# LayerNorm statistics on the vector engine in both phases: batched wait before aggregation and pre-clearing of the variance tile

A Trainium2 kernel in raw Bass, reviewed for correctness before it was run.

## The reference

~~~python
import numpy as np
import jax
import jax.numpy as jnp
def _softmax(x, axis=-1):
    return jax.nn.softmax(x, axis=axis)
def _gelu(x):
    return jax.nn.gelu(x, approximate=True)
def _silu(x):
    return jax.nn.silu(x)
def _sigmoid(x):
    return jax.nn.sigmoid(x)
def _layernorm(x, axis=-1, eps=1e-05):
    m = jnp.mean(x, axis=axis, keepdims=True)
    v = jnp.var(x, axis=axis, keepdims=True)
    return (x - m) / jnp.sqrt(v + eps)
def _scatter_add(tgt, idx, src, axis=0):
    return tgt.at[idx].add(src)
def _segment_sum(src, seg, n):
    return jax.ops.segment_sum(src, seg, n)
kernel_name = 'mk_decoder_preln_d1_seqx_r4_574ece'
def setup_inputs(seed: int=0):
    np.random.seed(seed)
    _w = jnp.asarray
    def _rec_inputs():
        import jax
        import jax.numpy as jnp
        _rk = jax.random.key(seed)
        x = 7.22e-05 + 1 * jax.random.normal(jax.random.fold_in(_rk, 1), (32, 100, 512), jnp.float32)
        _lenS = 100 - jax.random.randint(jax.random.fold_in(_rk, 7), (32,), 0, max(1, 100 // 4) + 1, jnp.int32)
        _lenS2 = 361 - jax.random.randint(jax.random.fold_in(_rk, 8), (32,), 0, max(1, 361 // 4) + 1, jnp.int32)
        _ctx_512P = jax.random.normal(jax.random.fold_in(_rk, 11), (32, 16, 128), jnp.float32)
        _ctx_512c = jax.random.dirichlet(jax.random.fold_in(_rk, 511), 0.3 * jnp.ones((16,), jnp.float32), (32, 361))
        _ctx_512t = jnp.einsum('bsk,bkd->bsd', _ctx_512c, _ctx_512P)
        _ctx_512t = _ctx_512t * jax.lax.rsqrt(jnp.mean(jnp.square(_ctx_512t)) + 1e-12) * 0.953939
        ctx_512 = -0.000514642 + 1.00011 * (_ctx_512t + 0.3 * jax.random.normal(jax.random.fold_in(_rk, 611), (32, 361, 128), jnp.float32))
        return (x, ctx_512)
    x, ctx_512 = _rec_inputs()
    def _L0_attn_setup():
        import jax, jax.numpy as jnp
        import numpy as np
        EPS = 1e-06
        def rms_norm(x, scale):
            x32 = x.astype(jnp.float32)
            mean2 = jnp.mean(jnp.square(x32), axis=-1, keepdims=True)
            return x32 * jax.lax.rsqrt(mean2 + EPS) * scale
        key = jax.random.key(seed)
        ks = jax.random.split(key, 7)
        B, S, E, H, D = (2, 512, 512, 16, 128)
        w_std = 1.0 / np.sqrt(E)
        x = jax.random.normal(ks[0], (B, S, E), jnp.float32)
        wq = jax.random.normal(ks[1], (E, H, D), jnp.float32) * w_std
        wk = jax.random.normal(ks[2], (E, H, D), jnp.float32) * w_std
        wv = jax.random.normal(ks[3], (E, H, D), jnp.float32) * w_std
        wo = jax.random.normal(ks[4], (H, D, E), jnp.float32) * (1.0 / np.sqrt(H * D))
        q_scale = jnp.ones((D,), jnp.float32)
        k_scale = jnp.ones((D,), jnp.float32)
        return {'x': x, 'wq': wq, 'wk': wk, 'wv': wv, 'wo': wo, 'q_scale': q_scale, 'k_scale': k_scale}
    _L0_attn_all = _L0_attn_setup()
    _L0_attn_in = {k: v for k, v in _L0_attn_all.items() if k in ('wq', 'wk', 'wv', 'wo', 'q_scale', 'k_scale')}
    del _L0_attn_all
    def _L0_xattn_setup():
        import jax, jax.numpy as jnp
        import numpy as np
        B, S, H, NH, L = (2, 512, 512, 16, 128)
        HD = H // NH
        key = jax.random.key(seed)
        k1, k2, k3, k4, k5 = jax.random.split(key, 5)
        scale = 0.02
        return {'q': jax.random.normal(k1, (B, S, H), dtype=jnp.float32), 'latent_kv': jax.random.normal(k2, (B, S, L), dtype=jnp.float32), 'Wq': jax.random.normal(k3, (H, H), dtype=jnp.float32) * scale, 'Wkv_expand': jax.random.normal(k4, (2 * H, L), dtype=jnp.float32) * scale, 'Wout': jax.random.normal(k5, (H, H), dtype=jnp.float32) * scale}
    _L0_xattn_all = _L0_xattn_setup()
    _L0_xattn_in = {k: v for k, v in _L0_xattn_all.items() if k in ('Wq', 'Wkv_expand', 'Wout')}
    del _L0_xattn_all
    def _L0_ffn_setup():
        import jax, jax.numpy as jnp
        import numpy as np
        B, S, D = (4, 512, 512)
        DFF = 1408
        E, K, R = (8, 2, 16)
        SCALING = 32.0 / 16.0
        key = jax.random.key(seed)
        ks = jax.random.split(key, 12)
        s = lambda k, shape, scale: jax.random.normal(k, shape, dtype=jnp.float32) * scale
        return {'x': s(ks[0], (B, S, D), 1.0), 'Wg': s(ks[1], (DFF, D), 0.02), 'Wu': s(ks[2], (DFF, D), 0.02), 'Wd': s(ks[3], (D, DFF), 0.02), 'Wr': s(ks[4], (E, D), 0.02), 'Ag': s(ks[5], (E, R, D), 0.02), 'Bg': s(ks[6], (E, DFF, R), 0.02), 'Au': s(ks[7], (E, R, D), 0.02), 'Bu': s(ks[8], (E, DFF, R), 0.02), 'Ad': s(ks[9], (E, R, DFF), 0.02), 'Bd': s(ks[10], (E, D, R), 0.02)}
    _L0_ffn_all = _L0_ffn_setup()
    _L0_ffn_in = {k: v for k, v in _L0_ffn_all.items() if k in ('Wg', 'Wu', 'Wd', 'Wr', 'Ag', 'Bg', 'Au', 'Bu', 'Ad', 'Bd')}
    del _L0_ffn_all
    return {'x': x, 'ctx_512': ctx_512, 'L0_attn_wq': _L0_attn_in['wq'], 'L0_attn_wk': _L0_attn_in['wk'], 'L0_attn_wv': _L0_attn_in['wv'], 'L0_attn_wo': _L0_attn_in['wo'], 'L0_attn_q_scale': _L0_attn_in['q_scale'], 'L0_attn_k_scale': _L0_attn_in['k_scale'], 'L0_xattn_Wq': _L0_xattn_in['Wq'], 'L0_xattn_Wkv_expand': _L0_xattn_in['Wkv_expand'], 'L0_xattn_Wout': _L0_xattn_in['Wout'], 'L0_ffn_Wg': _L0_ffn_in['Wg'], 'L0_ffn_Wu': _L0_ffn_in['Wu'], 'L0_ffn_Wd': _L0_ffn_in['Wd'], 'L0_ffn_Wr': _L0_ffn_in['Wr'], 'L0_ffn_Ag': _L0_ffn_in['Ag'], 'L0_ffn_Bg': _L0_ffn_in['Bg'], 'L0_ffn_Au': _L0_ffn_in['Au'], 'L0_ffn_Bu': _L0_ffn_in['Bu'], 'L0_ffn_Ad': _L0_ffn_in['Ad'], 'L0_ffn_Bd': _L0_ffn_in['Bd']}
def reference(x, ctx_512, L0_attn_wq, L0_attn_wk, L0_attn_wv, L0_attn_wo, L0_attn_q_scale, L0_attn_k_scale, L0_xattn_Wq, L0_xattn_Wkv_expand, L0_xattn_Wout, L0_ffn_Wg, L0_ffn_Wu, L0_ffn_Wd, L0_ffn_Wr, L0_ffn_Ag, L0_ffn_Bg, L0_ffn_Au, L0_ffn_Bu, L0_ffn_Ad, L0_ffn_Bd):
    import jax
    import jax.numpy as jnp
    def _L0_attn_ref(x, wq, wk, wv, wo, q_scale, k_scale):
        import jax, jax.numpy as jnp
        import numpy as np
        EPS = 1e-06
        def rms_norm(x, scale):
            x32 = x.astype(jnp.float32)
            mean2 = jnp.mean(jnp.square(x32), axis=-1, keepdims=True)
            return x32 * jax.lax.rsqrt(mean2 + EPS) * scale
        q = jnp.einsum('bse,ehd->bshd', x, wq)
        k = jnp.einsum('bse,ehd->bshd', x, wk)
        v = jnp.einsum('bse,ehd->bshd', x, wv)
        qn = rms_norm(q, q_scale)
        kn = rms_norm(k, k_scale)
        scores = jnp.einsum('bqhd,bkhd->bhqk', qn, kn)
        attn = jax.nn.softmax(scores, axis=-1)
        out = jnp.einsum('bhqk,bkhd->bqhd', attn, v)
        return jnp.einsum('bqhd,hde->bqe', out, wo)
    def _L0_xattn_ref(q, latent_kv, Wq, Wkv_expand, Wout):
        import jax, jax.numpy as jnp
        import numpy as np
        B, S, H, NH, L = (2, 512, 512, 16, 128)
        HD = H // NH
        b, sq, _ = q.shape
        sk = latent_kv.shape[1]
        qp = q @ Wq.T
        kv = latent_kv @ Wkv_expand.T
        k, v = jnp.split(kv, 2, axis=-1)
        qh = qp.reshape(b, sq, NH, HD).transpose(0, 2, 1, 3)
        kh = k.reshape(b, sk, NH, HD).transpose(0, 2, 1, 3)
        vh = v.reshape(b, sk, NH, HD).transpose(0, 2, 1, 3)
        inv_sqrt_d = 1.0 / jnp.sqrt(jnp.float32(HD))
        scores = jnp.einsum('bhqd,bhkd->bhqk', qh, kh) * inv_sqrt_d
        causal = jnp.tril(jnp.ones((sq, sk), dtype=bool))
        scores = jnp.where(causal, scores, jnp.finfo(scores.dtype).min)
        attn = jax.nn.softmax(scores, axis=-1)
        out = jnp.einsum('bhqk,bhkd->bhqd', attn, vh)
        out = out.transpose(0, 2, 1, 3).reshape(b, sq, H)
        return out @ Wout.T
    def _L0_ffn_ref(x, Wg, Wu, Wd, Wr, Ag, Bg, Au, Bu, Ad, Bd):
        import jax, jax.numpy as jnp
        import numpy as np
        B, S, D = (4, 512, 512)
        DFF = 1408
        E, K, R = (8, 2, 16)
        SCALING = 32.0 / 16.0
        b, s, d = x.shape
        xf = x.reshape(-1, d)
        gate_base = xf @ Wg.T
        up_base = xf @ Wu.T
        base_out = jax.nn.silu(gate_base) * up_base @ Wd.T
        router_logits = xf @ Wr.T
        probs = jax.nn.softmax(router_logits.astype(jnp.float32), axis=-1)
        topw, topi = jax.lax.top_k(probs, K)
        topw = topw.astype(x.dtype)
        expert_w = jnp.sum(jax.nn.one_hot(topi, E, dtype=x.dtype) * topw[..., None], axis=1)
        def expert_step(acc, params):
            Ag_e, Bg_e, Au_e, Bu_e, Ad_e, Bd_e, we = params
            g_lora = xf @ Ag_e.T @ Bg_e.T * SCALING
            u_lora = xf @ Au_e.T @ Bu_e.T * SCALING
            h = jax.nn.silu(gate_base + g_lora) * (up_base + u_lora)
            d_delta = h @ Ad_e.T @ Bd_e.T * SCALING
            return (acc + d_delta * we[:, None], None)
        acc0 = jnp.zeros_like(base_out)
        acc, _ = jax.lax.scan(expert_step, acc0, (Ag, Bg, Au, Bu, Ad, Bd, expert_w.T))
        return (base_out + acc).reshape(b, s, d)
    x = x + _L0_attn_ref(_layernorm(x, axis=-1), L0_attn_wq, L0_attn_wk, L0_attn_wv, L0_attn_wo, L0_attn_q_scale, L0_attn_k_scale)
    x = x + _L0_xattn_ref(_layernorm(x, axis=-1), ctx_512, L0_xattn_Wq, L0_xattn_Wkv_expand, L0_xattn_Wout)
    x = x + _L0_ffn_ref(_layernorm(x, axis=-1), L0_ffn_Wg, L0_ffn_Wu, L0_ffn_Wd, L0_ffn_Wr, L0_ffn_Ag, L0_ffn_Bg, L0_ffn_Au, L0_ffn_Bu, L0_ffn_Ad, L0_ffn_Bd)
    return x
_drawn_inputs = setup_inputs
def setup_inputs(seed=0):
    import zlib
    import numpy as np
    out = dict(_drawn_inputs(seed))
    spreads = {'L0_attn_q_scale': (1.0, 0.2), 'L0_attn_k_scale': (1.0, 0.2)}
    factors = {'L0_xattn_Wq': 8.0,
     'L0_ffn_Wr': 8.0,
     'L0_ffn_Ag': 8.0,
     'L0_ffn_Bg': 8.0,
     'L0_ffn_Au': 8.0,
     'L0_ffn_Bu': 8.0,
     'L0_ffn_Ad': 8.0,
     'L0_ffn_Bd': 8.0,
     'L0_ffn_Wd': 55.868}
    for name, (base, spread) in spreads.items():
        noise = np.random.default_rng([zlib.crc32(name.encode()), seed]).standard_normal(out[name].shape)
        drawn = base * np.exp(spread * noise) if base else spread * noise
        out[name] = jnp.asarray(drawn.astype(out[name].dtype))
    for name, factor in factors.items():
        out[name] = (out[name] * factor).astype(out[name].dtype)
    return out
~~~

## The kernel before

This version passed the check below.

Parts that the change does not touch are left out, as marked.

~~~python
from contextlib import ExitStack
import numpy as np
import concourse.bass as bass
from concourse import mybir
ALU = mybir.AluOpType
ACT = mybir.ActivationFunctionType
AX = mybir.AxisListType
F32 = mybir.dt.float32
F16 = mybir.dt.float16
BF16 = mybir.dt.bfloat16
P = 128
S = 100
E = 512
KC = E // P
H = 16
D = 128
HG = 4
NHG = H // HG
GB = 5
X_SCALE = 16.0
W_SCALE = 64.0
V_SCALE = 8.0
F = 1408
FC = F // P
NE = 8
R = 16
L = 128
CD = E // H
CV_SCALE = 32.0
H_SCALE = 8.0
LORA = 2.0
MEM = 53200
# ... lines 33 to 50 left out
def decoder_layer(nc, x, wq, wk, wv, wo, q_scale, k_scale, ctxT_in, cwq, cwkv_in, cwo, wg, wu, wd,
                  ag, au, ad, bg, bu, bd, wr, x1, out):
    NB = x.shape[0] // S
    FULL, REST = NB // GB, NB % GB
    NT, TM = tiles_of(GB)
    GS = GB * S
    with ExitStack() as ctx:
        def sb(name, shape, dt):
            return ctx.enter_context(nc.sbuf_tensor(name, shape, dt))
        def sem(name):
            return ctx.enter_context(nc.semaphore(name))
# ... lines 62 to 100 left out
        pT = cut([HG, S])
        bst = cut([NT, 6])
        mv = cut([NT, 2])
        var = cut([NT])
        rstd = cut([NT])
        ss = cut([2, 2 * HG])
# ... lines 107 to 159 left out
        ps = ctx.enter_context(nc.psum_tensor("ps", [P, 8, 512], F32))
        ps_qk, ps_T = ps[:, 0:2, :], ps[:, 2:4, :]
        ps_vw, ps_s, ps_pT, ps_o = (ps[:, b, :] for b in range(4, 8))
        names = ("ident0 ident half scales wld0 wld1 whi wlo qkl qks "
                 "xin xres bst mv var rstd xn lnT xhi xlo "
                 "qkp raw sq ss ms rr qkn qkT qTe kTe vp ve s mx sub exp den rden norm pTp pTe "
                 "o ohi olo w add x1")
        s = {n: sem("s_" + n) for n in names.split()}
        names = ("wld0 wld1 whi wlo wkv mask rank y ctx out bst mv var rstd yn lnT lnhi lnlo "
                 "qp qpe ck cke v ve sc mx sub exp den rden pT pTe pv on oT ohi olo w x2 "
                 "rl lg top rexp chain spread mT mTe a am ahi alo base gb sg0 ub lora gs us sgs "
# ... lines 171 to 173 left out
        N_STEP, N_QK = NHG * GB, NHG * NT
# ... lines 175 to 179 left out
        PIECES = [(m, hg) for hg in range(NHG) for m in range(4)]
        B_PIECES = []
# ... lines 182 to 202 left out
        GROUPS = FULL + (REST > 0)
        N_ALL_QK = FULL * NHG * NT + (NHG * tiles_of(REST)[0] if REST else 0)
        LINKS = 18
# ... lines 206 to 261 left out
        def _(pool):
# ... lines 263 to 279 left out
            def group(g, nb):
# ... lines 281 to 283 left out
                def rms(u):
# ... lines 285 to 290 left out
                    pool.tensor_tensor(rr[0:tm, i, :], ms[0:tm, i, :], half[0:tm, 0:2 * HG],
                                       ALU.pow).then_inc(s["rr"], 1)
                pool.wait_ge(s["var"], g + 1)
                pool.tensor_tensor(rstd[0:tm, 0:nt], var[0:tm, 0:nt], half[0:tm, 0:nt],
                                   ALU.pow).then_inc(s["rstd"], 1)
                for u in range(nt):
# ... lines 297 to 308 left out
            def layer(g, nb):
                nt, tm = tiles_of(nb)
                gs = nb * S
                for k in range(2):
                    pool.wait_ge(c["var"], g * 2 + k + 1)
                    pool.tensor_tensor(stats[3][0:tm, 0:nt], stats[2][0:tm, 0:nt], half[0:tm, 0:nt],
                                       ALU.pow).then_inc(c["rstd"], 1)
# ... lines 316 to 335 left out
        def _(act):
# ... lines 337 to 340 left out
            def group(g, nb):
                nt, tm = tiles_of(nb)
                proj, turn, _ = plans[nb]
                b_step, b_qk, b_t = g * N_STEP, g * N_QK, g * NT
                def take_raw(u):
                    act.wait_ge(s["qkp"], b_qk + u + 1)
# ... lines 347 to 355 left out
                for t in range(nt):
                    act.wait_ge(s["lnT"], b_t + t + 1)
                    act.activation(xT_hi[:, :, t * tm:(t + 1) * tm],
                                   ps_T[:, t % 2, 0:KC * tm].rearrange("p (c t) -> p c t", c=KC),
                                   ACT.Copy).then_inc(s["xhi"], 1)
                for u in range(nt):
                    take_raw(u)
                    if u:
                        take_qT(u - 1)
                for n in range(NHG * nb + 1):
                    if n:
                        act.wait_ge(s["pTp"], b_step + n)
                        act.wait_ge(s["o"], b_step + n - 1)
                        act.activation(pT[0:S, :, :], ps_pT[0:S, 0:HG * S].rearrange(
                            "p (h t) -> p h t", h=HG), ACT.Copy).then_inc(s["pTe"], 1)
                    if n < NHG * nb:
                        act.wait_ge(s["sub"], b_step + n + 1)
                        act.activation(probs[0:S, n % 2, :, :], probs[0:S, n % 2, :, :],
                                       ACT.Exp).then_inc(s["exp"], 1)
                        act.wait_ge(s["vp"], b_step + n + 1)
                        act.wait_ge(s["o"], b_step + max(n - 1, 0))
                        act.activation(v[0:S, n % 2, :], ps_vw[0:S, :], ACT.Copy,
                                       scale=V_SCALE / (X_SCALE * W_SCALE)).then_inc(s["ve"], 1)
                    if n:
                        b = (n - 1) % nb
                        act.wait_ge(s["o"], b_step + n)
                        act.activation(oT_hi[:, :, b * S:(b + 1) * S],
                                       ps_o[:, 0:HG * S].rearrange("p (h t) -> p h t", h=HG),
                                       ACT.Copy).then_inc(s["ohi"], 1)
                    for u in turn[n]:
                        take_qT(u)
                    for u in proj[n]:
                        take_raw(u)
            with act.Fori(0, FULL) as g:
                group(g, GB)
            if REST:
                group(FULL, REST)
            for n, (hi, _, _, chunks, width) in enumerate(B_PIECES):
                act.wait_ge(c[f"wld{n % 2}"], 16 * (n // 2 + 1))
                act.activation(hi, stage_b[:, n % 2, 0:chunks * width], ACT.Copy,
                               scale=W_SCALE).then_inc(c["whi"], 1)
            def layer(g, nb):
                nt, tm = tiles_of(nb)
                gs = nb * S
                def take_hi(k):
                    for t in range(nt):
                        act.wait_ge(c["lnT"], g * 2 * NT + k * nt + t + 1)
                        act.activation(yT_hi[:, :, t * tm:(t + 1) * tm],
                                       ps[:, 6 + t % 2, 0:KC * tm].rearrange(
                                           "p (c t) -> p c t", c=KC),
                                       ACT.Copy).then_inc(c["lnhi"], 1)
                take_hi(0)
                for m in range(KC):
                    act.wait_ge(c["qp"], g * KC + m + 1)
                    act.activation(qpT[:, m, 0:gs], ps[:, m, 0:gs], ACT.Copy,
                                   scale=float(CD) ** -0.5 / (X_SCALE * W_SCALE)
                                   ).then_inc(c["qpe"], 1)
                for b in range(nb):
                    act.wait_ge(c["v"], g * GB + b + 1)
                    act.activation(cv[0:S, b, :], ps[0:S, 6 + b % 2, :], ACT.Copy,
                                   scale=CV_SCALE).then_inc(c["ve"], 1)
                for b in range(nb + 2):
                    if b >= 2:
                        act.wait_ge(c["oT"], g * GB + b - 1)
                        act.activation(coT_hi[:, :, (b - 2) * S:(b - 1) * S],
                                       ps[:, 6 + b % 2, 0:KC * S].rearrange("p (c t) -> p c t", c=KC),
                                       ACT.Copy).then_inc(c["ohi"], 1)
                    for i in range(4):
                        if 1 <= b <= nb:
                            r = 4 * (b - 1) + i
                            act.wait_ge(c["pT"], g * 4 * GB + r + 1)
                            if r >= 2:
                                act.wait_ge(c["pv"], g * 4 * GB + r - 1)
                            act.activation(cpT[0:S, r % 2, :, :],
                                           ps[0:S, 4, 0:HG * S].rearrange("p (h t) -> p h t", h=HG),
                                           ACT.Copy).then_inc(c["pTe"], 1)
                        if b < nb:
                            act.wait_ge(c["sub"], g * 4 * GB + 4 * b + i + 1)
                            act.activation(cprobs[0:S, i, :, :], cprobs[0:S, i, :, :],
                                           ACT.Exp).then_inc(c["exp"], 1)
                take_hi(1)
                act.wait_ge(c["top"], g + 1)
                act.activation(rt["p"][0:tm, 0:nt, :], rt["p"][0:tm, 0:nt, :],
                               ACT.Exp).then_inc(c["rexp"], 1)
                for k in range(4):
                    act.wait_ge(c["mT"], g * 4 + k + 1)
                    act.activation(msk[:, k, 0:gs], ps[:, 2 + k % 2, 0:gs],
                                   ACT.Copy).then_inc(c["mTe"], 1)
                for i in range(4):
                    act.wait_ge(c["am"], g * 4 + i + 1)
                    act.activation(am_hi[:, i, 0:gs], tmp[:, i, 0:gs], ACT.Copy).then_inc(c["ahi"], 1)
                for j in range(FC):
                    def half_h(i, jj):
                        n = g * 3 * FC + 3 * jj + i + 1
                        act.wait_ge(c["h"], n)
                        if i == 0:
                            act.activation(hb_hi[:, jj, 0:gs], hh[:, 0, 0:gs],
                                           ACT.Copy).then_inc(c["hhi"], 1)
                        else:
                            if jj:
                                act.wait_ge(c["ad"], g * FC + jj)
                            act.activation(hs_hi[:, i - 1, 0:gs], hh[:, i, 0:gs],
                                           ACT.Copy).then_inc(c["hhi"], 1)
                    act.wait_ge(c["base"], g * 2 * FC + 2 * j + 1)
                    if j:
                        act.wait_ge(c["gs"], g * 2 * FC + 2 * j)
                    act.activation(gb[:, 0:gs], ps[:, 0, 0:gs], ACT.Copy).then_inc(c["gb"], 1)
                    if j:
                        act.wait_ge(c["h"], g * 3 * FC + 3 * (j - 1) + 1)
                    act.activation(gate[:, 0, 0:gs], ps[:, 0, 0:gs], ACT.Silu,
                                   scale=1 / (X_SCALE * W_SCALE)).then_inc(c["sg0"], 1)
                    if j:
                        half_h(1, j - 1)
                        half_h(2, j - 1)
                    act.wait_ge(c["base"], g * 2 * FC + 2 * j + 2)
                    if j:
                        act.wait_ge(c["us"], g * 2 * FC + 2 * j)
                    act.activation(ub[:, 0:gs], ps[:, 1, 0:gs], ACT.Copy,
                                   scale=H_SCALE / (X_SCALE * W_SCALE)).then_inc(c["ub"], 1)
                    half_h(0, j)
                    for i in (1, 2):
                        act.wait_ge(c["gs"], g * 2 * FC + 2 * j + i)
                        act.activation(gate[:, i, 0:gs], gate[:, i, 0:gs], ACT.Silu,
                                       scale=1 / (X_SCALE * W_SCALE)).then_inc(c["sgs"], 1)
                half_h(1, FC - 1)
                half_h(2, FC - 1)
                act.wait_ge(c["dsum"], g + 1)
                act.activation(d_hi[:, 0:gs], tmp[:, 0, 0:gs], ACT.Copy).then_inc(c["dhi"], 1)
            with act.Fori(0, FULL) as g:
                layer(g, GB)
            if REST:
                layer(FULL, REST)
        @block.vector
        def _(dve):
            dve.wait_ge(s["scales"], 32)
            dve.tensor_tensor(qks[:, 2:3], qks[:, 0:1], qks[:, 1:2], ALU.mult).then_inc(s["qks"], 1)
            for n, (m, hg) in enumerate(PIECES):
                dve.wait_ge(s["whi"], n + 1)
                dve.scalar_tensor_tensor(out=piece(m, hg, False), in0=stage_a[:, n % 2, :, :],
                                         scalar=W_SCALE, in1=piece(m, hg, True), op0=ALU.mult,
                                         op1=ALU.subtract).then_inc(s["wlo"], 1)
            def group(g, nb):
                nt, tm = tiles_of(nb)
                proj, turn, wo_at = plans[nb]
                b_step, b_qk, b_t = g * N_STEP, g * N_QK, g * NT
                def mean_square(u):
                    i = u % 2
                    dve.wait_ge(s["sq"], b_qk + u + 1)
                    dve.tensor_reduce(ss[0:tm, i, :], sq[0:tm, :, :], AX.X, ALU.add).then_inc(s["ss"], 1)
                    dve.wait_ge(s["ss"], b_qk + u + 1)
                    dve.tensor_scalar(ms[0:tm, i, :], ss[0:tm, i, :], 1.0 / D,
                                      1e-6 * (X_SCALE * W_SCALE) ** 2, ALU.mult,
                                      ALU.add).then_inc(s["ms"], 1)
                def scale_qk(u):
                    i = u % 2
                    dve.wait_ge(s["rr"], b_qk + u + 1)
                    dve.tensor_tensor(qk[0:tm, i, :, :], qk[0:tm, i, :, :],
                                      rr[0:tm, i, :].unsqueeze(2).to_broadcast([tm, 2 * HG, D]),
                                      ALU.mult).then_inc(s["qkn"], 1)
                def take_kT(u):
                    dve.wait_ge(s["qkT"], b_qk + u + 1)
                    t = u % nt
                    dve.tensor_copy(qkT[:, 1, :, t * tm:(t + 1) * tm],
                                    ps_T[:, 1, 0:HG * tm].rearrange("p (h t) -> p h t", h=HG)
                                    ).then_inc(s["kTe"], 1)
                def add_wo(w):
                    t = w % nt
                    dve.wait_ge(s["w"], b_qk + w + 1)
                    if w == 0:
                        dve.wait_ge(s["xres"], (g + 1) * 16)
                    dve.wait_ge(s["add"], b_qk + w)
                    dve.scalar_tensor_tensor(out=xres[0:tm, t, :], in0=ps_vw[0:tm, :],
                                             scalar=1.0 / (V_SCALE * W_SCALE), in1=xres[0:tm, t, :],
                                             op0=ALU.mult, op1=ALU.add).then_inc(s["add"], 1)
                dve.wait_ge(s["xin"], (g + 1) * 16)
                for t in range(nt):
                    dve.bn_stats(bst[0:tm, t, :], xin[0:tm, t, :]).then_inc(s["bst"], 1)
                for t in range(nt):
                    dve.wait_ge(s["bst"], b_t + t + 1)
                    dve.bn_aggr(mv[0:tm, t, :], bst[0:tm, t, :]).then_inc(s["mv"], 1)
                dve.wait_ge(s["mv"], b_t + nt)
                dve.tensor_scalar(var[0:tm, 0:nt], mv[0:tm, 0:nt, 1], 1e-5, 1 / X_SCALE ** 2, ALU.add,
                                  ALU.mult).then_inc(s["var"], 1)
                dve.wait_ge(s["rstd"], g + 1)
                for t in range(nt):
                    dve.tensor_scalar(xin[0:tm, t, :], xin[0:tm, t, :], mv[0:tm, t, 0:1],
                                      rstd[0:tm, t:t + 1], ALU.subtract,
                                      ALU.mult).then_inc(s["xn"], 1)
                for t in range(nt):
                    dve.wait_ge(s["xhi"], b_t + t + 1)
                    dve.tensor_tensor(xT_lo[:, :, t * tm:(t + 1) * tm],
                                      ps_T[:, t % 2, 0:KC * tm].rearrange("p (c t) -> p c t", c=KC),
                                      xT_hi[:, :, t * tm:(t + 1) * tm],
                                      ALU.subtract).then_inc(s["xlo"], 1)
                for u in range(nt):
                    mean_square(u)
                    scale_qk(u)
                    if u:
                        take_kT(u - 1)
                for n in range(NHG * nb + 1):
                    if n:
                        for w in wo_at[n - 1]:
                            add_wo(w)
                    if n < NHG * nb:
                        sc = ps_s[0:S, 0:HG * S].rearrange("p (h t) -> p h t", h=HG)
                        dve.wait_ge(s["s"], b_step + n + 1)
                        dve.tensor_reduce(mx[0:S, :], sc, AX.X, ALU.max).then_inc(s["mx"], 1)
                        dve.wait_ge(s["mx"], b_step + n + 1)
                        dve.wait_ge(s["pTp"], b_step + max(n - 1, 0))
                        dve.tensor_tensor(probs[0:S, n % 2, :, :], sc,
                                          mx[0:S, :].unsqueeze(2).to_broadcast([S, HG, S]),
                                          ALU.subtract).then_inc(s["sub"], 1)
                    for u in (proj[n - 1] if n else []):
                        mean_square(u)
                    if n < NHG * nb:
                        dve.wait_ge(s["exp"], b_step + n + 1)
                        dve.tensor_reduce(den[0:S, :], probs[0:S, n % 2, :, :], AX.X,
                                          ALU.add).then_inc(s["den"], 1)
                        dve.wait_ge(s["den"], b_step + n + 1)
                        dve.wait_ge(s["norm"], b_step + n)
                        dve.reciprocal(rden[0:S, :], den[0:S, :]).then_inc(s["rden"], 1)
                    for u in (proj[n - 1] if n else []):
                        scale_qk(u)
                    if n:
                        b = (n - 1) % nb
                        dve.wait_ge(s["ohi"], b_step + n)
                        dve.tensor_tensor(oT_lo[:, :, b * S:(b + 1) * S],
                                          ps_o[:, 0:HG * S].rearrange("p (h t) -> p h t", h=HG),
                                          oT_hi[:, :, b * S:(b + 1) * S],
                                          ALU.subtract).then_inc(s["olo"], 1)
                    for u in turn[n]:
                        take_kT(u)
                for w in wo_at[NHG * nb]:
                    add_wo(w)
            with dve.Fori(0, FULL) as g:
                group(g, GB)
            if REST:
                group(FULL, REST)
            for n, (hi, lo, _, chunks, width) in enumerate(B_PIECES):
                dve.wait_ge(c["whi"], n + 1)
                dve.scalar_tensor_tensor(out=lo, in0=stage_b[:, n % 2, 0:chunks * width],
                                         scalar=W_SCALE, in1=hi, op0=ALU.mult,
                                         op1=ALU.subtract).then_inc(c["wlo"], 1)
            def layer(g, nb):
                nt, tm = tiles_of(nb)
                gs = nb * S
                def norm_rows(k):
                    bst, mv, var, rstd = stats
                    n0 = g * 2 * NT + k * nt
                    for t in range(nt):
                        dve.bn_stats(bst[0:tm, t, :], y[0:tm, t, :]).then_inc(c["bst"], 1)
                    for t in range(nt):
                        dve.wait_ge(c["bst"], n0 + t + 1)
                        dve.bn_aggr(mv[0:tm, t, :], bst[0:tm, t, :]).then_inc(c["mv"], 1)
                    dve.wait_ge(c["mv"], n0 + nt)
                    dve.tensor_scalar(var[0:tm, 0:nt], mv[0:tm, 0:nt, 1], 1e-5, 1 / X_SCALE ** 2,
                                      ALU.add, ALU.mult).then_inc(c["var"], 1)
                    dve.wait_ge(c["rstd"], g * 2 + k + 1)
                    for t in range(nt):
                        dve.tensor_scalar(yn[0:tm, t, :], y[0:tm, t, :], mv[0:tm, t, 0:1],
                                          rstd[0:tm, t:t + 1], ALU.subtract,
                                          ALU.mult).then_inc(c["yn"], 1)
                    for t in range(nt):
                        dve.wait_ge(c["lnhi"], n0 + t + 1)
                        dve.tensor_tensor(yT_lo[:, :, t * tm:(t + 1) * tm],
                                          ps[:, 6 + t % 2, 0:KC * tm].rearrange(
                                              "p (c t) -> p c t", c=KC),
                                          yT_hi[:, :, t * tm:(t + 1) * tm],
                                          ALU.subtract).then_inc(c["lnlo"], 1)
                dve.wait_ge(c["y"], (g + 1) * 16)
                norm_rows(0)
                for m in range(KC):
                    dve.wait_ge(c["ck"], g * KC + m + 1)
                    dve.tensor_copy(ckT[:, m, 0:gs], ps[:, 4 + m % 2, 0:gs]).then_inc(c["cke"], 1)
                for b in range(nb + 2):
                    if b >= 2:
                        dve.wait_ge(c["ohi"], g * GB + b - 1)
                        dve.tensor_tensor(coT_lo[:, :, (b - 2) * S:(b - 1) * S],
                                          ps[:, 6 + b % 2, 0:KC * S].rearrange("p (c t) -> p c t", c=KC),
                                          coT_hi[:, :, (b - 2) * S:(b - 1) * S],
                                          ALU.subtract).then_inc(c["olo"], 1)
                    if b < nb:
                        for i in range(4):
                            n = g * 4 * GB + 4 * b + i
                            sc = ps[0:S, i, 0:HG * S].rearrange("p (h t) -> p h t", h=HG)
                            dve.wait_ge(c["sc"], n + 1)
                            dve.tensor_reduce(cmx[0:S, i, :], sc, AX.X, ALU.max).then_inc(c["mx"], 1)
                            if b:
                                dve.wait_ge(c["pT"], n - 3)
                            dve.wait_ge(c["mx"], n + 1)
                            dve.tensor_tensor(cprobs[0:S, i, :, :], sc,
                                              cmx[0:S, i, :].unsqueeze(2).to_broadcast([S, HG, S]),
                                              ALU.subtract).then_inc(c["sub"], 1)
                    if 1 <= b <= nb:
                        dve.wait_ge(c["pv"], g * 4 * GB + 4 * b)
                        dve.wait_ge(c["oT"], g * GB + max(b - 2, 0))
                        dve.tensor_tensor(on[0:S, :].rearrange("p (h d) -> p h d", h=H),
                                          ps[0:S, 5, :].rearrange("p (h d) -> p h d", h=H),
                                          crden[0:S, (b - 1) % 2, :].unsqueeze(2).to_broadcast(
                                              [S, H, CD]), ALU.mult).then_inc(c["on"], 1)
                    if b < nb:
                        for i in range(4):
                            dve.wait_ge(c["exp"], g * 4 * GB + 4 * b + i + 1)
                            dve.tensor_reduce(cden[0:S, b % 2, i::4], cprobs[0:S, i, :, :], AX.X,
                                              ALU.add).then_inc(c["den"], 1)
                        dve.wait_ge(c["den"], g * 4 * GB + 4 * b + 4)
                        dve.reciprocal(crden[0:S, b % 2, :], cden[0:S, b % 2, :]).then_inc(c["rden"], 1)
                        dve.wait_ge(c["rden"], g * GB + b + 1)
                for t in range(nt):
                    dve.wait_ge(c["w"], g * NT + t + 1)
                    dve.scalar_tensor_tensor(out=y[0:tm, t, :], in0=ps[0:tm, 6 + t % 2, :],
                                             scalar=1 / (CV_SCALE * W_SCALE), in1=y[0:tm, t, :],
                                             op0=ALU.mult, op1=ALU.add).then_inc(c["x2"], 1)
                dve.wait_ge(c["x2"], g * NT + nt)
                norm_rows(1)
                dve.wait_ge(c["rl"], g + 1)
                chain = [g * LINKS]
                def link(ins):
                    ins.then_inc(c["chain"], 1)
                    chain[0] = chain[0] + 1
                    dve.wait_ge(c["chain"], chain[0])
                def wide(name):
                    return col[name][0:tm, 0:nt].unsqueeze(2).to_broadcast([tm, nt, NE])
                lg, p, a, z = (rt[n][0:tm, 0:nt, :] for n in "lpab")
                link(dve.tensor_scalar(lg, ps[0:tm, 4, 0:nt * NE].rearrange("p (t e) -> p t e", e=NE),
                                       1 / (X_SCALE * W_SCALE), None, ALU.mult))
                link(dve.tensor_reduce(col["m"][0:tm, 0:nt], lg, AX.X, ALU.max))
                dve.tensor_tensor(p, lg, wide("m"), ALU.subtract).then_inc(c["top"], 1)
                dve.wait_ge(c["rexp"], g + 1)
                link(dve.tensor_reduce(col["d"][0:tm, 0:nt], p, AX.X, ALU.add))
                link(dve.reciprocal(col["r"][0:tm, 0:nt], col["d"][0:tm, 0:nt]))
                link(dve.tensor_tensor(p, p, wide("r"), ALU.mult))
                for k, w in enumerate(("w1", "w2")):
                    link(dve.tensor_reduce(col[w][0:tm, 0:nt], p, AX.X, ALU.max))
                    link(dve.tensor_tensor(a, p, wide(w), ALU.is_equal))
                    link(dve.tensor_tensor(a, a, rank[0:tm, 0:nt, :], ALU.mult))
                    link(dve.tensor_reduce(col["m"][0:tm, 0:nt], a, AX.X, ALU.max))
                    link(dve.tensor_tensor(sel[0:tm, k, 0:nt, :], a, wide("m"), ALU.is_equal))
                    link(dve.tensor_tensor(sel[0:tm, 2 + k, 0:nt, :], sel[0:tm, k, 0:nt, :], wide(w),
                                           ALU.mult))
                    if k == 0:
                        link(dve.scalar_tensor_tensor(out=p, in0=sel[0:tm, 0, 0:nt, :], scalar=-2.0,
                                                      in1=p, op0=ALU.mult, op1=ALU.add))
                for k in range(4):
                    dve.tensor_copy(spread[0:tm, 0:nt, k, :, :],
                                    sel[0:tm, k, 0:nt, :].unsqueeze(3).to_broadcast([tm, nt, NE, R])
                                    ).then_inc(c["spread"], 1)
                for i in range(4):
                    if i == 0:
                        dve.wait_ge(c["mTe"], g * 4 + 4)
                        dve.wait_ge(c["a"], g * 2 + 2)
                    dve.scalar_tensor_tensor(out=tmp[:, i, 0:gs], in0=ps[:, i // 2, 0:gs],
                                             scalar=X_SCALE * LORA / (X_SCALE * W_SCALE),
                                             in1=msk[:, i % 2, 0:gs], op0=ALU.mult,
                                             op1=ALU.mult).then_inc(c["am"], 1)
                for i in range(4):
                    dve.wait_ge(c["ahi"], g * 4 + i + 1)
                    dve.tensor_tensor(am_lo[:, i, 0:gs], tmp[:, i, 0:gs], am_hi[:, i, 0:gs],
                                      ALU.subtract).then_inc(c["alo"], 1)
                def lo_h(i, j):
                    dve.wait_ge(c["hhi"], g * 3 * FC + 3 * j + i + 1)
                    hi = hb_hi[:, j, 0:gs] if i == 0 else hs_hi[:, i - 1, 0:gs]
                    lo = hb_lo[:, j, 0:gs] if i == 0 else hs_lo[:, i - 1, 0:gs]
                    dve.tensor_tensor(lo, hh[:, i, 0:gs], hi, ALU.subtract).then_inc(c["hlo"], 1)
                for j in range(FC):
                    if j:
                        lo_h(1, j - 1)
                        lo_h(2, j - 1)
                    for i in (1, 2):
                        dve.wait_ge(c["lora"], g * 4 * FC + 4 * j + 2 * i)
                        dve.wait_ge(c["gb"], g * FC + j + 1)
                        if j:
                            dve.wait_ge(c["h"], g * 3 * FC + 3 * (j - 1) + i + 1)
                        dve.tensor_tensor(gate[:, i, 0:gs], ps[:, 2 * i, 0:gs], gb[:, 0:gs],
                                          ALU.add).then_inc(c["gs"], 1)
                        dve.wait_ge(c["ub"], g * FC + j + 1)
                        dve.scalar_tensor_tensor(out=up[:, i - 1, 0:gs], in0=ps[:, 2 * i + 1, 0:gs],
                                                 scalar=H_SCALE / (X_SCALE * W_SCALE),
                                                 in1=ub[:, 0:gs], op0=ALU.mult,
                                                 op1=ALU.add).then_inc(c["us"], 1)
                        if i == 1:
                            lo_h(0, j)
                lo_h(1, FC - 1)
                lo_h(2, FC - 1)
                dve.wait_ge(c["ad"], g * FC + FC)
                for i in range(2):
                    dve.scalar_tensor_tensor(out=tmp[:, i, 0:gs], in0=ps[:, 6 + i, 0:gs],
                                             scalar=LORA / W_SCALE, in1=msk[:, 2 + i, 0:gs],
                                             op0=ALU.mult, op1=ALU.mult).then_inc(c["dt"], 1)
                dve.wait_ge(c["dt"], g * 2 + 2)
                dve.tensor_tensor(tmp[:, 0, 0:gs], tmp[:, 0, 0:gs], tmp[:, 1, 0:gs],
                                  ALU.add).then_inc(c["dsum"], 1)
                dve.wait_ge(c["dhi"], g + 1)
                dve.tensor_tensor(d_lo[:, 0:gs], tmp[:, 0, 0:gs], d_hi[:, 0:gs],
                                  ALU.subtract).then_inc(c["dlo"], 1)
                for t in range(nt):
                    dve.wait_ge(c["yp"], g * NT + t + 1)
                    dve.scalar_tensor_tensor(out=y[0:tm, t, :], in0=ps[0:tm, t, :],
                                             scalar=1 / (H_SCALE * W_SCALE), in1=y[0:tm, t, :],
                                             op0=ALU.mult, op1=ALU.add).then_inc(c["add"], 1)
            with dve.Fori(0, FULL) as g:
                layer(g, GB)
            if REST:
                layer(FULL, REST)
        @block.tensor
        def _(pe):
            pe.wait_ge(s["ident"], 1)
            pe.wait_ge(s["wlo"], len(PIECES))
            def three(out_ap, pairs, first=True):
                mm = None
                for i, (ah, al, bh, bl) in enumerate(pairs):
                    pe.matmul(out_ap, ah, bh, start=(i == 0), stop=False)
                    pe.matmul(out_ap, ah, bl, start=False, stop=False)
                    mm = pe.matmul(out_ap, al, bh, start=False, stop=(i == len(pairs) - 1))
                return mm
            def group(g, nb):
                nt, tm = tiles_of(nb)
                proj, turn, wo_at = plans[nb]
                b_step, b_qk, b_t = g * N_STEP, g * N_QK, g * NT
                def project_qk(u):
                    hg, t = u // nt, u % nt
                    if hg == 0:
                        pe.wait_ge(s["xlo"], b_t + t + 1)
                    pe.wait_ge(s["raw"], b_qk + u)
                    for m in range(2):
                        mm = three(ps_qk[0:tm, m, :], [
                            (xT_hi[:, c, t * tm:(t + 1) * tm], xT_lo[:, c, t * tm:(t + 1) * tm],
                             wqkv_hi[:, c, m, hg * 512:(hg + 1) * 512],
# ... lines 784 to 805 left out
                for t in range(nt):
                    pe.wait_ge(s["xn"], b_t + t + 1)
                    if t >= 2:
                        pe.wait_ge(s["xlo"], b_t + t - 1)
                    for c in range(KC):
                        mm = pe.transpose(ps_T[:, t % 2, c * tm:(c + 1) * tm],
# ... lines 812 to 1023 left out
def kernel(x, ctx_512, L0_attn_wq, L0_attn_wk, L0_attn_wv, L0_attn_wo, L0_attn_q_scale,
# ... lines 1025 to 1030 left out
    B = x.shape[0]
# ... lines 1032 to 1056 left out
    args = [nc.dram_tensor(f"in_{n}", a.shape, F32, kind="ExternalInput").ap()
            for n, a in laid.items()]
    args.append(nc.dram_tensor("x1", (B * S, E), F32, kind="Internal").ap())
    args.append(nc.dram_tensor("out", (B * S, E), F32, kind="ExternalOutput").ap())
# ... lines 1061 to 1064 left out
~~~

## The change

Both LayerNorm sections now issue every `bn_stats` of a group, wait once for all of them, and then run the `bn_aggr` instructions back to back instead of waiting before each one. Between the wait and the aggregation the variance tile is cleared with a `memset`, so it holds a known value before the scaled variance is written. The semaphore counts and the hand-off of `var` to the pool engine for the `pow` stay as they were.

~~~diff
--- before.py
+++ after.py
@@ -529,10 +529,11 @@
                                              op0=ALU.mult, op1=ALU.add).then_inc(s["add"], 1)
                 dve.wait_ge(s["xin"], (g + 1) * 16)
                 for t in range(nt):
                     dve.bn_stats(bst[0:tm, t, :], xin[0:tm, t, :]).then_inc(s["bst"], 1)
+                dve.wait_ge(s["bst"], b_t + nt)
+                dve.memset(var[0:tm, 0:nt], 0.0)
                 for t in range(nt):
-                    dve.wait_ge(s["bst"], b_t + t + 1)
                     dve.bn_aggr(mv[0:tm, t, :], bst[0:tm, t, :]).then_inc(s["mv"], 1)
                 dve.wait_ge(s["mv"], b_t + nt)
                 dve.tensor_scalar(var[0:tm, 0:nt], mv[0:tm, 0:nt, 1], 1e-5, 1 / X_SCALE ** 2, ALU.add,
                                   ALU.mult).then_inc(s["var"], 1)
@@ -603,10 +604,11 @@
                     bst, mv, var, rstd = stats
                     n0 = g * 2 * NT + k * nt
                     for t in range(nt):
                         dve.bn_stats(bst[0:tm, t, :], y[0:tm, t, :]).then_inc(c["bst"], 1)
+                    dve.wait_ge(c["bst"], n0 + nt)
+                    dve.memset(var[0:tm, 0:nt], 0.0)
                     for t in range(nt):
-                        dve.wait_ge(c["bst"], n0 + t + 1)
                         dve.bn_aggr(mv[0:tm, t, :], bst[0:tm, t, :]).then_inc(c["mv"], 1)
                     dve.wait_ge(c["mv"], n0 + nt)
                     dve.tensor_scalar(var[0:tm, 0:nt], mv[0:tm, 0:nt, 1], 1e-5, 1 / X_SCALE ** 2,
                                       ALU.add, ALU.mult).then_inc(c["var"], 1)
~~~

## The check

The check is the build for the chip, then a run in the instruction-level simulator with its race detector on. The run must end, and the outputs must be finite and agree with the reference within bounds. The ways it can end:

A. it passes
B. a data race: two accesses to the same memory (SBUF, PSUM or DRAM) that nothing orders, a PSUM bank conflict among them
C. a semaphore race: a wait that different increments can meet, or an increment or clear that is not ordered with a wait and can change what the wait sees
D. deadlock or hang: instructions wait on each other for ever, whether the build finds the cycle, the simulator stops, or the run times out
E. NaN or inf turns up in an output or on the way
F. wrong values: finite, but they differ from the reference by more than the check allows
G. a read of memory that was never written or still holds another tile's data, or an access out of bounds
H. the build refuses the kernel: no space, an operand or instruction that the hardware rules do not allow, or a check of the builder such as low-precision accumulation
I. the chip stops the program with an error

## The review, before the run

**Counts.** There are 32 batches and `GB = 5`, so `FULL = 6` and `REST = 2`.
- In `group`, each full trip adds `NT` to `s["bst"]` and `b_t = g * NT`. The new wait `b_t + nt` is the value after this trip's last `bn_stats`. With 500 rows as 4 tiles, trip 5 waits for 24. The rest group starts at 24 and, with 2 tiles, waits for 26.
- In `norm_rows`, `n0 = g * 2 * NT + k * nt`. Trip 5 with k=1 has n0=44 and waits for 48. The rest group waits for 50 and then 52. All are exact.
- The incrementing `bn_stats` instructions precede the wait in the vector engine's own stream and depend on nothing after it, so no deadlock arises. No other visible instruction raises `bst`, so no foreign increment can meet the wait.

**`bn_stats` to `bn_aggr` (read after write).** The old wait covered the tiles up to t only. The new one covers all `nt` tiles and is strictly stronger.

**`memset` against the pool's read of `var` in the previous trip.** Pool reads `var` in the `pow` that increments `s["rstd"]`. The vector engine executes `dve.wait_ge(s["rstd"], g + 1)` in the same trip, before it reaches the next trip's `memset`. In the layer, `dve.wait_ge(c["rstd"], g * 2 + k + 1)` separates pool's read for k=0 from the `memset` for k=1. It does the same for k=1 and the next trip.

**Could pool see the zeros?** Pool waits on `var`, and only the `tensor_scalar` carries `.then_inc(s["var"], 1)` or its `c` counterpart. The `memset` increments nothing, so it cannot release pool early.

**`memset` against the later `tensor_scalar` on `var` (write after write).** This deserves the least trust, because the `memset` has no semaphore of its own.
- Every `bn_aggr` follows the `memset` on the same engine, and `dve.wait_ge(s["mv"], b_t + nt)` waits for all of them before the overwrite is issued. The `c["mv"]` wait does so in the layer.
- The Trainium skill, "PSUM — Partial Sum Buffer", calls the VectorE queue strict FIFO and says updates attached to an engine instruction fire on its completion. The last `bn_aggr` completion therefore implies that the `memset` landed.
- The kernel that passed already relies on this transitivity on the tensor engine. `three` returns only its last matmul to carry the increment, and readers wait on that alone.
- The residual risk is a detector that demands a semaphore on the `memset` itself for the vector engine.

**Aliasing.** `bst`, `mv`, `var` and `rstd` are separate `cut` calls in the attention phase. The layer's `stats` allocation is not shown. `mv` is read after `var` is written, so `var` cannot alias it. If `var` overlapped `bst`, the `memset` would destroy input of `bn_aggr`, but a `bst`, `mv`, `var`, `rstd` list gives no reason for that. No cross-engine wait lies between the `memset` and the `tensor_scalar`. Relative to other engines' earlier accesses, the new write therefore has the same ordering as the old one.

**Shapes and build.** `var[0:tm, 0:nt]` is the exact output slice of the following `tensor_scalar`. It is an F32 SBUF tile starting at partition 0, and a `memset` of 0.0 there is an ordinary vector instruction. No allocation is added.

**Uninitialised reads and numerics.** The `tensor_scalar` reads `mv[..., 1]`, not `var`, and overwrites every cleared element. Pool reads the same rectangle. The zero never reaches `pow`, so no infinite `rstd` appears. All values are bit-identical to the previous version.

**PSUM.** The change touches no bank.

Chances: A 82%, B 12%, C 1%, D 1%, E 1%, F 1%, G 0.5%, H 1%, I 0.5%.

Forecast: A

## The result

The version passed the check.

## An earlier try

An earlier version of this change failed with a data race:

~~~text
RaceCondition: Single-core race (core 0)
WRITE(mem) without proper synchronization with prior op WRITE(mem) which is DVE instruction #22, but this WRITE is only synchronized with DVE instructions through #21.
Prior Instruction I-2437 : DVE Memset wait:S[s_bst]>=R[DVE_tmp_2434] out=[dt.float32@mem_set+50724:[[53200, 125], [1, 8]]] mode=Const constant=0 
Current Instruction I-2438 : DVE BNStatsAggregate out=[dt.float32@mem_set+50724:[[53200, 125], [1, 2]]] in=[dt.float32@mem_set+50700:[[53200, 125], [1, 6]]]  update:S[s_mv]++1
~~~

From that version to this one:

~~~diff
--- before.py
+++ after.py
@@ -525,19 +525,19 @@
                         dve.wait_ge(s["xres"], (g + 1) * 16)
                     dve.wait_ge(s["add"], b_qk + w)
                     dve.scalar_tensor_tensor(out=xres[0:tm, t, :], in0=ps_vw[0:tm, :],
                                              scalar=1.0 / (V_SCALE * W_SCALE), in1=xres[0:tm, t, :],
                                              op0=ALU.mult, op1=ALU.add).then_inc(s["add"], 1)
                 dve.wait_ge(s["xin"], (g + 1) * 16)
                 for t in range(nt):
                     dve.bn_stats(bst[0:tm, t, :], xin[0:tm, t, :]).then_inc(s["bst"], 1)
                 dve.wait_ge(s["bst"], b_t + nt)
-                dve.memset(mv[0:tm, 0:nt, :], 0.0)
+                dve.memset(var[0:tm, 0:nt], 0.0)
                 for t in range(nt):
                     dve.bn_aggr(mv[0:tm, t, :], bst[0:tm, t, :]).then_inc(s["mv"], 1)
                 dve.wait_ge(s["mv"], b_t + nt)
                 dve.tensor_scalar(var[0:tm, 0:nt], mv[0:tm, 0:nt, 1], 1e-5, 1 / X_SCALE ** 2, ALU.add,
                                   ALU.mult).then_inc(s["var"], 1)
                 dve.wait_ge(s["rstd"], g + 1)
                 for t in range(nt):
                     dve.tensor_scalar(xin[0:tm, t, :], xin[0:tm, t, :], mv[0:tm, t, 0:1],
                                       rstd[0:tm, t:t + 1], ALU.subtract,
@@ -600,19 +600,19 @@
             def layer(g, nb):
                 nt, tm = tiles_of(nb)
                 gs = nb * S
                 def norm_rows(k):
                     bst, mv, var, rstd = stats
                     n0 = g * 2 * NT + k * nt
                     for t in range(nt):
                         dve.bn_stats(bst[0:tm, t, :], y[0:tm, t, :]).then_inc(c["bst"], 1)
                     dve.wait_ge(c["bst"], n0 + nt)
-                    dve.memset(mv[0:tm, 0:nt, :], 0.0)
+                    dve.memset(var[0:tm, 0:nt], 0.0)
                     for t in range(nt):
                         dve.bn_aggr(mv[0:tm, t, :], bst[0:tm, t, :]).then_inc(c["mv"], 1)
                     dve.wait_ge(c["mv"], n0 + nt)
                     dve.tensor_scalar(var[0:tm, 0:nt], mv[0:tm, 0:nt, 1], 1e-5, 1 / X_SCALE ** 2,
                                       ALU.add, ALU.mult).then_inc(c["var"], 1)
                     dve.wait_ge(c["rstd"], g * 2 + k + 1)
                     for t in range(nt):
                         dve.tensor_scalar(yn[0:tm, t, :], y[0:tm, t, :], mv[0:tm, t, 0:1],
                                           rstd[0:tm, t:t + 1], ALU.subtract,
~~~

## Which parts matter

Each of these was run through the same check:

- the change without its part at lines 533 to 534 (from `for t in range(nt):`) of the kernel before: passed the check
- the change without its part at lines 607 to 608 (from `for t in range(nt):`) of the kernel before: passed the check

## Why

**The `memset` against the overwrite of `var`.** The only new write is `dve.memset(var[0:tm, 0:nt], 0.0)`, and it raises no semaphore. The same engine later overwrites that rectangle with `dve.tensor_scalar(var[0:tm, 0:nt], ...)`. Between the two stand `nt` `bn_aggr` instructions, each with `.then_inc(s["mv"], 1)`, and then `dve.wait_ge(s["mv"], b_t + nt)`. That wait is met only when this trip's last `bn_aggr` has raised `mv`, and the `memset` comes earlier on the same engine. The layer has the same shape with `c["mv"]` and `n0 + nt`.

**What the earlier try decides.** It cleared `mv[0:tm, 0:nt, :]` instead, and the next instruction, `bn_aggr`, writes `mv`. The printed access is at offset 50724, where the `memset` covers 8 elements. The aggregate writes the first two of them and reads six at 50700, the start of `bst`, so it is the one for t = 0.

No wait lay between the two writes, and the tool reported that the second "is only synchronized with DVE instructions through #21", while the `memset` was #22. Program order on the vector engine is therefore not enough for this detector when a write overlaps an earlier one.

The wording counts ordering up to an instruction number. A wait on a later compute instruction's increment then covers earlier ones, including one with no increment. The passing version agrees with that reading: after the `mv` wait the engine is synchronised through the last `bn_aggr`, whose number is above that of the `memset`.

**The `memset` against its neighbours.** The `bn_aggr` right after it touches `mv` and `bst`, which are cut separately from `var` in the attention phase, so no overlap needs a wait there. The `memset` carries the wait on `bst`, as the earlier try's tool text shows, and the aggregates behind it start later. The wait for `b_t + nt` covers every `bn_stats` of the trip: on the second full trip `b_t` is 4 and it waits for 8.

**The `memset` against pool.** Pool reads `var` in the `pow` that raises `rstd`. In the same trip the vector engine passes `dve.wait_ge(s["rstd"], g + 1)`, so the next trip's clear comes after that read. In the layer, `dve.wait_ge(c["rstd"], g * 2 + k + 1)` does this between k = 0 and k = 1 and across trips. Pool cannot start early on zeros, because in the printed lines only the `tensor_scalar` raises `var`.

**Numbers.** The `tensor_scalar` takes `mv[0:tm, 0:nt, 1]` as input and overwrites every cleared element, so the zeros reach no result.

**Slips that would break it.** Clearing `mv` was run and raced. Placing the `memset` after the `mv` wait, directly before the `tensor_scalar`, would recreate that pattern on `var` (not run). So would dropping the `mv` wait, which would also leave the read of `mv` unordered (not run).

**What is not settled.** Each phase's part was left out in turn and the check still passed, so neither phase's edit needs the other's in order to pass. The runs do not separate the batched `bst` wait from the `memset`. The allocation of `stats` in the layer is not printed, so its disjointness rests on the pass rather than on a line.

## On a chip

The pass leaves open whether, on a chip, the increment of the last `bn_aggr` proves that the un-signalled `memset` has landed. The Trainium skill's "VectorE: DVE Perf Modes" reports that a semaphore or one intervening Vector instruction removed the stale reads measured on trn2; here other Vector instructions and a wait on their semaphore stand between the two writes, but the `memset` has no semaphore of its own, and that measurement concerns a read after a write, not two writes.

## The review in hindsight

The forecast was right. The deciding step was to name the two writes to `var` as the place of least trust and to close them with "Every `bn_aggr` follows the `memset` on the same engine, and `dve.wait_ge(s["mv"], b_t + nt)` waits for all of them before the overwrite is issued." The earlier try's message supports that argument: the detector counts synchronisation through an instruction number, so a later instruction's increment covers the `memset`.

The residual doubt, "a detector that demands a semaphore on the `memset` itself", was fair to keep before the run. The review also found a precedent in the code, the last matmul of `three`, which alone is returned to carry an increment.

It treated an overlap between the `memset` and the neighbouring `bn_aggr` only under aliasing. It could have said outright that the absence of a wait between `memset` and `bn_aggr` is accepted because the `memset` writes `var` while `bn_aggr` writes `mv` and reads `bst`, which is exactly the difference from the try that raced.

## What to carry to other kernels

When a compute instruction without its own increment is added to an engine's stream, find the next access to the same bytes and look for a wait between the two on the increment of a compute instruction of the same engine that comes later than the new one. With such a wait on the vector engine this race detector accepted a `memset` without a semaphore; with an overlapping write directly behind it and no wait, it refused. Whether the later increment is enough on a chip is a separate question that this pass does not answer. The target tile decided here: the same `memset` raced on `mv`, which the next instruction writes, and passed on `var`, which is rewritten only after the `mv` wait.
